# A change to a kernel

A Trainium2 kernel in raw Bass. Each change is traced through the code before it is run; then its result is given, and at the end why.

## The inputs

The reference program's inputs, by name, type and shape:

~~~text
x: float32 [4, 256, 256]
cond_2048: float32 [4, 256]
L0_cond_W_emb: float32 [256, 512]
L0_cond_b_emb: float32 [512]
L0_cond_g_norm: float32 [256]
L0_cond_W_qkv: float32 [256, 768]
L0_cond_g_q: float32 [16]
L0_cond_g_k: float32 [16]
L0_cond_W_out: float32 [256, 256]
L0_attn_W_qkv: float32 [256, 768]
L0_attn_W_out: float32 [256, 256]
L0_attn_b_out: float32 [256]
L0_ffn_w_gate: float32 [256, 1024]
L0_ffn_w_up: float32 [256, 1024]
L0_ffn_w_down: float32 [1024, 256]
L1_cond_W_ih: float32 [256, 768]
L1_cond_W_hh: float32 [256, 768]
L1_cond_b_ih: float32 [768]
L1_cond_b_hh: float32 [768]
L1_attn_w_qkv: float32 [256, 768]
L1_attn_w_o: float32 [256, 256]
L1_cond2_rms_weight: float32 [256]
L1_cond2_Wk: float32 [256, 256]
L1_cond2_Wo: float32 [256, 256]
L1_cond2_ln_gamma: float32 [256]
L1_cond2_ln_beta: float32 [256]
L1_ffn_Wr: float32 [256, 1]
L1_ffn_br: float32 [1]
L1_ffn_W1: float32 [256, 1024]
L1_ffn_b1: float32 [1024]
L1_ffn_W2: float32 [1024, 256]
L1_ffn_b2: float32 [256]
~~~

## The kernel

This version passes the check below. Parts that the changes do not touch are left out, as marked.

~~~python
from contextlib import ExitStack
import numpy as np
import concourse.bass as bass
from concourse import mybir
ALU = mybir.AluOpType
ACT = mybir.ActivationFunctionType
AX = mybir.AxisListType
F32 = mybir.dt.float32
BF16 = mybir.dt.bfloat16
I32 = mybir.dt.int32
RMAX = bass.bass_isa.ReduceOp.max
P = 128
B, S, D = 4, 256, 256
NH, HD = 16, 16
KC = D // P
ST = S // P
TOK = B * S
NT = TOK // P
FF = 1024
FC = FF // P
HC = NH * 32 // P
NBLK = 8
TOPK = S // 8
FP8_MAX = 448.0
EXP_BITS = 0x7F800000
C_ID = 0
C_TIE = C_ID + P
C_CAUS = C_TIE + ST * S
C_SLOT = C_CAUS + P
C_PART = C_SLOT + P
C_BASE = C_PART + KC
C_ROT = C_BASE + NT
C_ALL = C_ROT + ST * 2 * 2 * HD
# ... lines 34 to 53 left out
def build(nc, d, out):
    ctx = ExitStack()
    with ctx:
        def sb(name, shape, dt=F32):
            return ctx.enter_context(nc.sbuf_tensor(name, shape, dt))
        def psum(name, shape=(P, 512), dt=F32):
            return ctx.enter_context(nc.psum_tensor(name, list(shape), dt))
        def sem(name):
            return ctx.enter_context(nc.semaphore(name))
        cst = sb("cst", [P, C_ALL])
        w_emb = sb("w_emb", [P, KC, 2 * D])
        w_qkv1 = sb("w_qkv1", [P, KC, 3 * D])
        w_out1 = sb("w_out1", [P, KC, D])
        w_qkv2 = sb("w_qkv2", [P, KC, 3 * D])
# ... lines 68 to 79 stand in the diff
        g_norm = sb("g_norm", [P, KC])
        g_qk = sb("g_qk", [P, 2, HD])
        b_out2 = sb("b_out2", [P, KC])
        b_rz = sb("b_rz", [P, 2, 2 * D])
        b_n = sb("b_n", [P, KC])
        bhn = sb("bhn", [P, KC, 32])
        xT = sb("xT", [P, KC, TOK])
        big = sb("big", [P, NT, 3 * D])
        x_tok = big[:, :, 0:D]
        xr_tok = big[:, :, D:2 * D]
# ... lines 90 to 99 stand in the diff
            lhs = " ".join(names)
            return work[:, at:at + n].rearrange(f"p ({lhs}) -> p {lhs}", **dict(zip(names, shape)))
        aT = sb("aT", [P, KC, S])
        oT = sb("oT", [P, KC, S])
        yT = sb("yT", [P, KC, S])
# ... lines 105 to 110 left out
        qkp = sb("qkp", [P, ST, 2 * NH, 32])
# ... lines 112 to 114 left out
        probs_b = sb("probs_b", [P, 4, 512])
# ... lines 116 to 124 left out
        banks8 = psum("banks8", (P, 8 * 512))
        bank = [banks8[:, 512 * k:512 * (k + 1)] for k in range(8)]
        pS, pT, pO, pM = bank[0:2], bank[2:4], bank[4], bank[5:8]
        pSQ, pSK, pQR, pOV = pM, pS, pT[0], (pT[1], pO)
        ident = cst[:, C_ID:C_ID + P]
# ... lines 130 to 143 left out
        zero8 = sb("zero8", [P, ST, 4])
        nraw = sb("nraw", [P, ST, NH])
# ... lines 146 to 171 stand in the diff
        pre_n = sb("pre_n", [P, 16])
        zz = sb("zz", [P, 192])
        signs = sb("signs", [P, 2])
        nzh = sb("nzh", [P, 24])
        ld_x = sem("ld_x")
        ld_c = sem("ld_c")
        ld_w1 = sem("ld_w1")
        rd_pe, rd_act, rd_dve, rd_pool = sem("rd_pe"), sem("rd_act"), sem("rd_dve"), sem("rd_pool")
        dve_step, act_step, pool_step = sem("dve_step"), sem("act_step"), sem("pool_step")
# ... lines 181 to 187 left out
        s_o, s_ot, s_otc, s_proj, s_y, s_qkv2, s_qkv2c = (sem(n) for n in ("s_o", "s_ot", "s_otc", "s_proj", "s_y", "s_qkv2", "s_qkv2c"))
        s_out = sem("s_out")
        s_ptr, s_ptc, s_over = sem("s_ptr"), sem("s_ptc"), sem("s_over")
# ... lines 191 to 199 stand in the diff
        (f_wt, f_wtc, f_x3, f_x3c, f_keys, f_ks, f_kms, f_kr, f_score, f_srow, f_sh, f_aexp, f_att, f_attb, f_attd, f_proj, f_projc,
         f_yT, f_y, f_var, f_rs8, f_dg, f_lb, f_lx, f_sel, f_wrow, f_fx, f_fxc, f_selT, f_selTc, f_h1, f_wsh, f_wexp, f_tw, f_twc,
         f_gelu, f_ol, f_xw, f_sc, f_out) = (sem("f_" + n) for n in (
# ... lines 203 to 209 left out
        LD_F, LD_B = 11, 7
# ... lines 211 to 218 stand in the diff
        ks, kscr, xw = (work[:, 4096 + D * n:4096 + D * (n + 1)] for n in range(3))
        fxT = part(4096 + 3 * D, KC, P)
# ... lines 221 to 231 left out
        def next_round(eng, n):
            for s in (rd_pe, rd_act, rd_dve, rd_pool):
                eng.wait_ge(s, n)
        def end_round(eng, last, n, rd):
            eng.wait_ge(last, n)
            eng.sem_inc(rd, 1)
        def keep_warm(n, bank):
            for _ in range(n):
                nc.tensor.matmul(bank[:, :], zero16[:, 0:P], zero16[:, :], start=True, stop=True, skip_group_check=True)
        def attn_pe(pe, base, i, causal=False, form=None, LEAD=8, ahead=None):
            n0, g0 = (i + base) * NH, (i + base) * (NH // 4)
# ... lines 243 to 274 left out
            def rows(g):
                if form is None:
                    pe.wait_ge(s_max, n0 + (4 * g + 4))
                else:
                    pe.wait_ge(s_split, i * (NH // 4) + (g + 1))
                for t in range(ST):
                    mm = nc.tensor.transpose(view(pQR)[:, t * P:(t + 1) * P], qkp[:, t, 4 * g:4 * g + 4, :].rearrange("p h e -> p (h e)"),
                                             ident if form is None else ident16[:, :])
                mm.then_inc(s_qr, 1)
# ... lines 284 to 462 left out
        class Chain:
            def __init__(self, eng, s, n0=0):
                self.eng, self.s, self.n0, self.n = eng, s, n0, 0
            def done(self, ins):
                self.n += 1
                ins.then_inc(self.s, 1)
                self.eng.wait_ge(self.s, self.n0 + self.n)
# ... lines 470 to 514 left out
        def phase2_dve(v, n1):
# ... lines 516 to 541 left out
            with v.Fori(0, B) as i:
                N = 5
# ... lines 544 to 552 left out
                for c in range(KC):
                    ch.done(nc.vector.scalar_tensor_tensor(xT[:, c, bass.ds(i * S, S)], pT[1][:, c * S:(c + 1) * S], b_out2[:, c:c + 1],
                                                           xT[:, c, bass.ds(i * S, S)], ALU.add, ALU.add))
                v.sem_inc(rd_dve, 1)
# ... lines 557 to 686 stand in the diff
            return h_ring[:, h_at(t):h_at(t) + 24].rearrange("p (b x) -> p b x", b=B)[:, :, 3 * c + 2]
        def blocks(a, e, w=2):
# ... lines 689 to 709 stand in the diff
                    for j in range(4):
                        mm = nc.tensor.matmul(bank[32 * j:32 * j + B, 0:64], h_col(t, c),
# ... lines 712 to 775 stand in the diff
                nc.scalar.activation(gate_z[:, :], bank_z[:, 0:64], ACT.Sigmoid, scale=-1.0).then_inc(g_sz, 1)
                if t + 1 < S:
                    seed_r(t + 1)
                act.wait_ge(g_pn, t + 1)
# ... lines 780 to 818 stand in the diff
                nc.vector.memset(a[:, :], 0.0).then_inc(g_zero, 1)
            v.wait_ge(g_zero, 5)
            for n in range(2):
# ... lines 822 to 828 stand in the diff
            v.wait_ge(g_zero, 9)
            v.sem_inc(g_h, 1)
# ... lines 831 to 840 stand in the diff
                if t == 0:
                    v.wait_ge(g_nd, 1)
                nc.vector.transpose(blocks(npair[:, 16 * (t % RING):16 * (t % RING) + 128], 0), bank_n[:, 0:64].rearrange("p (m n) -> p m n", m=KC)).then_inc(g_tn, 1)
                v.wait_ge(g_sr, t + 1)
# ... lines 845 to 850 left out
                v.wait_ge(g_th, t + 1)
                v.wait_ge(g_tz, t + 1)
# ... lines 853 to 865 stand in the diff
                    pe.wait_ge(s_stage3, n)
                for o, w0, w1 in ((pM[t][:, :], 0, 2 * D), (pM[2][:, t * D:(t + 1) * D], 2 * D, 3 * D)):
# ... lines 868 to 885 left out
        def phase5_act(act):
            next_round(act, 14)
            with act.Fori(0, B) as i:
# ... lines 889 to 893 left out
                nc.scalar.copy(oT[:, :, :].rearrange("p a b -> p (a b)"), pT[0][:, :]).then_inc(s_otc, 1)
                end_round(act, s_otc, i + 9, rd_act)
# ... lines 896 to 907 stand in the diff
            heads = lambda a: a.rearrange("p (n h e) -> p n h e", n=2, e=HD)
            def rotate(ch, n, tiles):
                if 0 in tiles:
                    ch.done(nc.vector.memset(qkp[:, :, 0:NH, HD], 0.0))
                for t in tiles:
# ... lines 913 to 915 left out
                    src, a, b = heads(pM[t][:, :]), heads(tmp[:, t, :]), heads(sq[:, t, :])
# ... lines 917 to 924 left out
            with v.Fori(0, B) as i:
                N = 5
# ... lines 927 to 1137 left out
        def _(sp):
# ... lines 1139 to 1160 left out
            with nc.allow_non_contiguous_dma(reason="small vectors by partition"):
                sp.dma_start(b_n[:, :], cols(d["L1_cond_b_ih"][2 * D:3 * D])).then_inc(ld_b, 16)
                sp.dma_start(b1[:, :], cols(d["L1_ffn_b1"])).then_inc(ld_f, 16)
            for t, a in ((rmsw, d["L1_cond2_rms_weight"]), (qrow, d["cond_2048"][1, :]), (gamma, d["L1_cond2_ln_gamma"]),
                         (beta, d["L1_cond2_ln_beta"]), (wr, d["L1_ffn_Wr"].rearrange("a b -> (a b)")), (b2, d["L1_ffn_b2"]),
# ... lines 1166 to 1180 stand in the diff
                for b in range(B):
# ... lines 1182 to 1187 stand in the diff
            for n in range(4):
                sp.wait_ge(f_out, n + 1)
                sp.dma_start(o_d[:, 2 * n:2 * n + 2, :], lx[:, 2 * n:2 * n + 2, :]).then_inc(s_out, 16)
            sp.wait_ge(s_out, 16 * 4)
        @block.tensor
        def _(pe):
# ... lines 1194 to 1202 left out
            for n in range(8):
                src, c, hf = (x_tok, xr_tok)[n // 4], n // 2 % 2, n % 2
# ... lines 1205 to 1283 left out
        def _(pool):
# ... lines 1285 to 1287 left out
            nc.gpsimd.tensor_tensor(rstd[:, :], nrm[:, 0, 0:NT], half[:, 0:NT], ALU.pow).then_inc(s_rstd, 1)
# ... lines 1289 to 1294 stand in the diff
                nc.gpsimd.tensor_copy(aT[:, :, :], xnT[:, :, bass.ds(nxt * S, S)]).then_inc(s_stage, 1)
                end_round(pool, s_stage, i + 2, rd_pool)
            phase2_pool(pool)
        @block.vector
        def _(v):
# ... lines 1300 to 1352 left out
            chain.done(nc.vector.tensor_tensor(wt1[:, :, :], ix[:, :, :], x0[:, :, :], ALU.subtract))
            chain.done(nc.vector.tensor_scalar(wt0[:, :, :], wt1[:, :, :], -1.0, 1.0, ALU.mult, ALU.add))
# ... lines 1355 to 1360 stand in the diff
            with v.Fori(0, B) as i:
                N = 9
# ... lines 1363 to 1398 left out
~~~

## The check

Each version is built for the chip and then run in the instruction-level simulator with its race detector on. The run must end, and the outputs must be finite and agree with the reference within bounds. A version can fail by a data race, a semaphore race, a deadlock, NaN or inf, wrong values, a read of memory that it has not written, or a refusal by the build. The simulator fills memory that was never written with NaN and refuses most reads of bytes that still belong to an earlier tile. The race detector takes semaphore waits and drains, with what follows from them, as order. Queue order serves between TensorE's matmuls and transposes, except in the row-tile case below; on another engine it does not order a compute instruction's write after an earlier compute instruction's read, whatever the distance. It also counts as data races, when nothing orders them, two engines on one PSUM bank and 32-partition quadrant, reads included; two matmuls from different row tiles of one tiling mode into one bank and quadrant; and two Pool instructions in which different Q7 cores both read or both write the same 16 partitions, the cores being counted from each operand's start partition. A wait on an engine's compute instruction covers its earlier compute instructions. Most reads of SBUF or PSUM bytes last written under another tensor's name are refused, padding included.

## Change 1, to the kernel above

~~~diff
--- before.py
+++ after.py
@@ -68,12 +68,14 @@
         w_out2 = sb("w_out2", [P, KC, D])
         w_gate = sb("w_gate", [P, KC, FF])
         shared = sb("shared", [P, 4 * HC * S])
-        w_up = shared[:, 0:KC * FF].rearrange("p (c n) -> p c n", c=KC)
+        w_kt = shared[:, 0:KC * FF].rearrange("p (c n) -> p c n", c=KC)
         w_down = shared[:, KC * FF:].rearrange("p (c n) -> p c n", c=FC)
         kz = [shared[:, j * HC * S:(j + 1) * HC * S].rearrange("p (c n) -> p c n", c=HC) for j in range(4)]
         w_ih = sb("w_ih", [P, KC, 3 * D])
         w_hh = w_qkv2[:, :, :].rearrange("p k (g n) -> p k g n", g=3)
         w_qkv3 = w_qkv1
+        up_flat = w_qkv1[:, :, :].rearrange("p k n -> p (k n)")
+        w_up = [up_flat[:, 512 * n:512 * (n + 1)] for n in range(3)] + [w_out1[:, :, :].rearrange("p k n -> p (k n)")]
         w_out3 = sb("w_out3", [P, KC, D])
         condT = sb("condT", [P, KC, B])
         b_emb = sb("b_emb", [P, 4])
@@ -90,10 +92,15 @@
         big_flat = big[:, :, :].rearrange("p a b -> p (a b)")
         g_tok = [big_flat[:, 4096 + 512 * k:4608 + 512 * k] for k in range(2)]
         xnT = sb("xnT", [P, KC, TOK])
-        hist = xnT[:, :, :].rearrange("p c (b t) -> p (c b) t", b=B)
+        RING, TILE, TILES, G2_DMAS = 64, 32, S // 32, 16
+        xn_flat = xnT[:, :, :].rearrange("p c n -> p (c n)")
+        hist = xn_flat.rearrange("p (t c b u) -> p t c b u", t=TILES, c=KC, b=B)
+        xg = xn_flat.rearrange("p (t c n) -> p t c n", t=TILES, c=KC)
+        grids = sb("grids", [P, 4 * B * S])
+        grid, x0, wt0, wt1 = (grids[:, B * S * n:B * S * (n + 1)].rearrange("p (b s) -> p b s", b=B) for n in range(4))
         work = sb("work", [P, 6144])
         npair = work[:, 4096:5248]
-        g_row = [a.rearrange("p (u g n) -> p u g n", u=32, g=2) for a in (big_flat[:, 0:4096], work[:, 0:4096])]
+        g_row = [a.rearrange("p (u g n) -> p u g n", u=32, g=2) for a in (big_flat[:, 0:4096], grids[:, :])]
         def part(at, *shape):
             n = int(np.prod(shape))
             names = "abc"[:len(shape)]
@@ -146,26 +153,18 @@
         zero16 = sb("zero16", [P, 512], BF16)
         later16 = sb("later16", [P, P], BF16)
         rinv2 = sb("rinv2", [P, ST, NH])
-        grid = sb("grid", [P, B, S])
         ix = grid
-        x0 = sb("x0", [P, B, S])
-        wt0 = sb("wt0", [P, B, S])
-        wt1 = sb("wt1", [P, B, S])
         ix1 = grid
-        gmat = oT
-        gm1 = yT
-        sg = [part(512 * k, 512) for k in range(2)]
-        hid = part(1024, FF)
+        hid, sgm, kept = (work[:, FF * n:FF * (n + 1)] for n in range(3))
+        keptT = part(3 * FF, FC, P)
         win = sb("win", [P, FF // 4, 4], BF16)
         c1p = sb("c1p", [P, FF // 4, 5], BF16)
         c2p = sb("c2p", [P, FF // 4, 2], BF16)
         c3p = sb("c3p", [P, FF // 4, 1], BF16)
-        kept = [part(2048 + FF * k, FF) for k in range(2)]
-        keptT = part(4096, FC, S)
-        h_abs = probs_b[:, 0:2, :].rearrange("p a b -> p (a b)")
-        bias_rz = sb("bias_rz", [P, 2 * D])
-        RING, TILE, TILES = 64, 32, S // 32
+        bias_rz = b_rz[:, 0, :]
         h_ring = sb("h_ring", [P, 24 * (RING + 1)])
+        gmats = [a.rearrange("p (k s) -> p k s", k=KC) for a in (w_emb[:, 0, :], w_emb[:, 1, :], h_ring[:, 0:512], h_ring[:, 512:1024])]
+        gm1 = h_ring[:, 1024:1536].rearrange("p (k s) -> p k s", k=KC)
         gate_r = sb("gate_r", [P, 64])
         gate_z = sb("gate_z", [P, 64])
         zr = sb("zr", [P, 16])
@@ -191,9 +190,9 @@
         s_rinv, s_rinv2, s_split = sem("s_rinv"), sem("s_rinv2"), sem("s_split")
         ld_b, ld_ud, ld_w2 = sem("ld_b"), sem("ld_ud"), sem("ld_w2")
         s_am, s_gmax, s_v8 = sem("s_am"), sem("s_gmax"), sem("s_v8")
-        s_gm, s_xg, s_xgc, s_gu, s_silu, s_hm, s_hs, s_hst, s_hstc, s_down, s_x2 = (sem(n) for n in (
-            "s_gm", "s_xg", "s_xgc", "s_gu", "s_silu", "s_hm", "s_hs", "s_hst", "s_hstc", "s_down", "s_x2"))
-        ld_hh, ld_w3, ld_f, g_zero = sem("ld_hh"), sem("ld_w3"), sem("ld_f"), sem("g_zero")
+        (e_grid, e_gm, e_xg, e_xgc, e_gate, e_up, e_sig, e_gc, e_uc, e_hid, e_kept, e_tr, e_trc, e_dn, e_x2, p_step, gm_step) = (sem("e_" + n) for n in (
+            "grid gm xg xgc gate up sig gc uc hid kept tr trc dn x2 pstep gmstep").split())
+        ld_hh, ld_w3, ld_f, g_zero, g_zero5 = sem("ld_hh"), sem("ld_w3"), sem("ld_f"), sem("g_zero"), sem("g_zero5")
         s_stage3, s_qkv3 = sem("s_stage3"), sem("s_qkv3")
         g_h, g_hist, g_rm, g_nm, g_zm, g_tr, g_tn, g_tz, g_sr, g_sz, g_th, g_pn, g_zh, g_gi, g_ni, g_gd, g_nd, g_act, g_g2, g_sdr, g_sdn, g_sdz, g_open, g_row0 = (sem("g_" + n) for n in (
             "h hist rm nm zm tr tn tz sr sz th pn zh gi ni gd nd act g2 sdr sdn sdz open row0").split())
@@ -211,8 +210,8 @@
         wk = w_emb[:, 0, :].rearrange("p (c n) -> p c n", c=KC)
         wo = w_emb[:, 1, :].rearrange("p (c n) -> p c n", c=KC)
         w_1, w_2 = w_gate, w_down
-        wkT = w_up[:, 0, 0:2 * D].rearrange("p (c n) -> p c n", c=KC)
-        woT = w_up[:, 0, 2 * D:4 * D].rearrange("p (c n) -> p c n", c=KC)
+        wkT = w_kt[:, 0, 0:2 * D].rearrange("p (c n) -> p c n", c=KC)
+        woT = w_kt[:, 0, 2 * D:4 * D].rearrange("p (c n) -> p c n", c=KC)
         ycT = xnT
         x3, ln, lx = (big[:, :, n * D:(n + 1) * D] for n in range(3))
         dg, sel, selT, h1T = (part(1024 * n, NT, P) for n in range(4))
@@ -557,130 +556,8 @@
                 assert ch.n == N, ch.n
             n2 = chain.n0 + chain.n + B * N
             phase3_dve(v, n2)
-        def phase3_pe(pe):
-            def resample(n, b0):
-                pe.wait_ge(s_gm, n)
-                for m in range(KC):
-                    for k in range(KC):
-                        mm = nc.tensor.matmul(pT[1][:, m * S:(m + 1) * S], gmat[:, k, m * P:(m + 1) * P], xT[:, k, b0],
-                                              start=(k == 0), stop=(k == KC - 1), skip_group_check=True)
-                mm.then_inc(s_xg, 1)
-            next_round(pe, 9)
-            resample(1, slice(0, S))
-            pe.wait_ge(ld_ud, 16 * 2)
-            with pe.Fori(0, B) as i:
-                nxt = pe.snap(((i + 1) % B) * S)
-                pe.wait_ge(s_xgc, i + 1)
-                pe.wait_ge(rd_act, i + 9)
-                for t in range(ST):
-                    for n in range(2):
-                        u = 2 * t + n
-                        if u >= 2:
-                            pe.wait_ge(s_silu, i * 4 + (u - 1))
-                            pe.wait_ge(s_hm, i * 4 + (u - 1))
-                        for bank, w in ((pS[n], w_gate), (pT[n], w_up)):
-                            for k in range(KC):
-                                mm = nc.tensor.matmul(bank[:, :], aT[:, k, t * P:(t + 1) * P], w[:, k, n * 512:(n + 1) * 512],
-                                                      start=(k == 0), stop=(k == KC - 1))
-                        mm.then_inc(s_gu, 1)
-                def by_hidden(t):
-                    for c in range(FC):
-                        mm = nc.tensor.transpose(pM[1 + c // 4][:, (c % 4) * P:(c % 4 + 1) * P], kept[t][:, c * P:(c + 1) * P], ident)
-                    mm.then_inc(s_hst, 1)
-                def down(t):
-                    pe.wait_ge(s_hstc, i * 2 + (t + 1))
-                    for m in range(KC):
-                        for c in range(FC):
-                            mm = nc.tensor.matmul((pM[0], pO)[t][:, m * P:(m + 1) * P], w_down[:, c, m * P:(m + 1) * P],
-                                                  keptT[:, c, t * P:(t + 1) * P], start=(c == 0), stop=(c == FC - 1), skip_group_check=True)
-                    mm.then_inc(s_down, 1)
-                keep_warm(8, pM[1])
-                pe.wait_ge(s_hs, i * 2 + 1)
-                pe.wait_ge(s_hm, i * 4 + 4)
-                by_hidden(0)
-                resample(i + 2, bass.ds(nxt, S))
-                down(0)
-                pe.wait_ge(s_hs, i * 2 + 2)
-                by_hidden(1)
-                down(1)
-                end_round(pe, s_down, i * 2 + 2, rd_pe)
-            gru_pe(pe)
-        def phase3_act(act):
-            act.wait_ge(ld_b, 16 * LD_B)
-            next_round(act, 9)
-            with act.Fori(0, B) as i:
-                for u in range(4):
-                    act.wait_ge(s_gu, i * 4 + (u + 1))
-                    if u >= 2:
-                        act.wait_ge(s_hm, i * 4 + (u - 1))
-                    nc.scalar.activation(sg[u % 2], pS[u % 2][:, :], ACT.Silu).then_inc(s_silu, 1)
-                for t in range(ST):
-                    act.wait_ge(s_hst, i * 2 + (t + 1))
-                    for b in range(2):
-                        a = nc.scalar.copy(keptT[:, 4 * b:4 * b + 4, t * P:(t + 1) * P], pM[1 + b][:, :].rearrange("p (c s) -> p c s", c=4))
-                    a.then_inc(s_hstc, 1)
-                end_round(act, s_hstc, i * 2 + 2, rd_act)
-            gru_act(act)
-        def phase3_pool(pool):
-            with pool.Fori(0, B) as i:
-                next_round(pool, i + 9)
-                pool.sem_inc(rd_pool, 1)
-            gru_pool(pool)
-        def phase3_dve(v, n2):
-            chain = Chain(v, dve_step, n2)
-            v.wait_ge(ld_b, 16 * LD_B)
-            chain.done(nc.vector.tensor_tensor(bias_rz[:, :], b_rz[:, 0, :], b_rz[:, 1, :], ALU.add))
-            quad = lambda a: a.rearrange("p (g e) -> p g e", e=4)
-            def resampling(ch, b):
-                for k in range(KC):
-                    for dst, idx, w in ((gmat, x0, wt0), (gm1, ix1, wt1)):
-                        a = nc.vector.scalar_tensor_tensor(dst[:, k:k + 1, :], idx[:, b, :], cst[:, C_PART + k:C_PART + k + 1],
-                                                           w[:, b, :], ALU.is_equal, ALU.mult)
-                ch.done(a)
-                nc.vector.tensor_tensor(gmat[:, :, :], gmat[:, :, :], gm1[:, :, :], ALU.add).then_inc(s_gm, 1)
-            def resampled(n):
-                v.wait_ge(s_xg, n)
-                nc.vector.tensor_copy(aT[:, :, :].rearrange("p a b -> p (a b)"), pT[1][:, :]).then_inc(s_xgc, 1)
-            next_round(v, 9)
-            resampling(chain, slice(0, 1))
-            resampled(1)
-            with v.Fori(0, B) as i:
-                N = 11
-                ch = Chain(v, dve_step, i * N + chain.n0 + chain.n)
-                nxt = v.snap((i + 1) % B)
-                resampling(ch, bass.ds(nxt, 1))
-                for t in range(ST):
-                    for n in range(2):
-                        u = 2 * t + n
-                        v.wait_ge(s_silu, i * 4 + (u + 1))
-                        nc.vector.tensor_tensor(hid[:, n * 512:(n + 1) * 512], sg[n], pT[n][:, :], ALU.mult).then_inc(s_hm, 1)
-                    v.wait_ge(s_hm, i * 4 + (2 * t + 2))
-                    ab = h_abs
-                    ch.done(nc.vector.tensor_scalar(ab.bitcast(I32), hid.bitcast(I32), 0x7FFFFFFF, None, ALU.bitwise_and))
-                    a4, h4 = quad(ab), quad(hid)
-                    nc.vector.tensor_tensor(c1p[:, :, 1:4], a4[:, :, 0:3], a4[:, :, 1:4], ALU.is_ge)
-                    nc.vector.tensor_tensor(c2p[:, :, :], a4[:, :, 0:2], a4[:, :, 2:4], ALU.is_ge)
-                    ch.done(nc.vector.tensor_tensor(c3p[:, :, :], a4[:, :, 0:1], a4[:, :, 3:4], ALU.is_ge))
-                    ch.done(nc.vector.tensor_tensor(win[:, :, :], c1p[:, :, 1:5], c1p[:, :, 0:4], ALU.subtract))
-                    nc.vector.tensor_tensor(win[:, :, 0:2], win[:, :, 0:2], c2p[:, :, :], ALU.add)
-                    ch.done(nc.vector.tensor_tensor(win[:, :, 2:4], win[:, :, 2:4], c2p[:, :, :], ALU.subtract))
-                    nc.vector.tensor_tensor(win[:, :, 0:1], win[:, :, 0:1], c3p[:, :, :], ALU.add)
-                    ch.done(nc.vector.tensor_tensor(win[:, :, 3:4], win[:, :, 3:4], c3p[:, :, :], ALU.subtract))
-                    for e in range(4):
-                        a = nc.vector.scalar_tensor_tensor(quad(kept[t])[:, :, e:e + 1], win[:, :, e:e + 1], float(2 - e), h4[:, :, e:e + 1],
-                                                           ALU.is_ge, ALU.mult)
-                    a.then_inc(s_hs, 1)
-                    v.wait_ge(s_hs, i * 2 + (t + 1))
-                for t in range(ST):
-                    v.wait_ge(s_down, i * 2 + (t + 1))
-                    nc.vector.tensor_tensor(xT[:, :, bass.ds(i * S + t * P, P)], (pM[0], pO)[t][:, 0:2 * P].rearrange("p (c s) -> p c s", c=KC),
-                                            xT[:, :, bass.ds(i * S + t * P, P)], ALU.add).then_inc(s_x2, 1)
-                    if t == 0:
-                        resampled(i + 2)
-                end_round(v, s_x2, i * 2 + 2, rd_dve)
-                assert ch.n == N, ch.n
-            gru_dve(v, chain.n0 + chain.n + B * N)
-        bank_r, bank_n, bank_z, bank_g, bank_i = pS[0], pS[1], pT[0], pT[1], pO
+        bank_r, bank_n, bank_z = pS[0], pS[1], pT[0]
+        bank_a, bank_b, bank_c, bank_d, bank_e = pT[1], pO, pM[0], pM[1], pM[2]
         def h_at(t):
             return 24 * (0 if t == 0 else 1 + (t - 1) % RING)
         def h_col(t, c):
@@ -689,21 +566,64 @@
             return a.rearrange("p (r m x) -> p m r x", r=32, m=KC, x=w)[:, :, :, e]
         def every(a, e, w=2):
             return a.rearrange("p (x e) -> p x e", e=w)[:, :, e]
-        def gru_pe(pe):
+        def of_tile(a, tile):
+            return a.rearrange("p (b s) -> p b s", b=B)[:, :, tile * TILE:(tile + 1) * TILE]
+        def by_token(a):
+            return a.rearrange("p (b u) -> p b u", b=B)
+        def phase3_pe(pe):
+            def resample(b):
+                pe.wait_ge(e_gm, b + 1)
+                if b >= 2:
+                    pe.wait_ge(e_xgc, b - 1)
+                for m in range(KC):
+                    for k in range(KC):
+                        mm = nc.tensor.matmul((bank_c, bank_d)[b % 2][:, m * S:(m + 1) * S], gmats[b][:, k, m * P:(m + 1) * P], xT[:, k, b * S:(b + 1) * S],
+                                              start=(k == 0), stop=(k == KC - 1), skip_group_check=True)
+                mm.then_inc(e_xg, 1)
+            def hidden_in(tile, n, up, ks=range(KC)):
+                if 0 in ks:
+                    if tile and (n, up) == (0, 0):
+                        pe.wait_ge(e_trc, 2 * tile)
+                    if tile and (n, up) == (1, 0):
+                        pe.wait_ge(e_x2, 2 * tile)
+                    if tile and (n, up) == (1, 1):
+                        pe.wait_ge(g_nd, tile)
+                bank = ((bank_c, bank_d), (bank_e, bank_b))[n][up]
+                for k in ks:
+                    mm = nc.tensor.matmul(bank[:, :], xg[:, tile, k, :], w_gate[:, k, n * 512:(n + 1) * 512] if not up else w_up[2 * k + n],
+                                          start=(k == 0), stop=(k == KC - 1), skip_group_check=True)
+                    if k == KC - 1:
+                        mm.then_inc((e_gate, e_up)[up], 1)
+            def by_hidden(tile, n):
+                pe.wait_ge(e_kept, 2 * tile + n + 1)
+                for c in range(4):
+                    mm = nc.tensor.transpose((bank_c, bank_d)[n][:, c * P:(c + 1) * P], kept[:, 512 * n + c * P:512 * n + (c + 1) * P], ident)
+                mm.then_inc(e_tr, 1)
+            def down(tile, m, cs=range(FC)):
+                if 0 in cs:
+                    pe.wait_ge(e_trc, 2 * tile + 2)
+                for c in cs:
+                    mm = nc.tensor.matmul(bank_e[:, m * P:(m + 1) * P], w_down[:, c, m * P:(m + 1) * P], keptT[:, c, :],
+                                          start=(c == 0), stop=(c == FC - 1), skip_group_check=True)
+                if FC - 1 in cs:
+                    mm.then_inc(e_dn, 1)
             def rows_in(tile, k):
+                if k == 0:
+                    pe.wait_ge(e_x2, 2 * tile + 2)
+                    if tile:
+                        pe.wait_ge(g_gd, 4 * tile)
                 for b in range(B):
                     at = b * S + tile * TILE
-                    mm = nc.tensor.matmul(bank_g[32 * b:32 * b + 32, :], xT[:, k, at:at + TILE], w_ih[:, k, 0:2 * D],
+                    mm = nc.tensor.matmul(bank_a[32 * b:32 * b + 32, :], xT[:, k, at:at + TILE], w_ih[:, k, 0:2 * D],
                                           start=(k == 0), stop=(k == KC - 1), skip_group_check=True)
                 if k == KC - 1:
                     mm.then_inc(g_gi, 1)
-            def cols_in(tile, m):
-                for k in range(KC):
-                    mm = nc.tensor.matmul(bank_i[:, m * P:(m + 1) * P], w_ih[:, k, 2 * D + m * P:2 * D + (m + 1) * P],
-                                          xT[:, k, :].rearrange("p (b s) -> p b s", b=B)[:, :, tile * TILE:(tile + 1) * TILE],
-                                          start=(k == 0), stop=(k == KC - 1), skip_group_check=True)
-                if m == KC - 1:
-                    mm.then_inc(g_ni, 1)
+            def cols_in(tile):
+                for m in range(KC):
+                    for k in range(KC):
+                        mm = nc.tensor.matmul(bank_b[:, m * P:(m + 1) * P], w_ih[:, k, 2 * D + m * P:2 * D + (m + 1) * P], of_tile(xT[:, k, :], tile),
+                                              start=(k == 0), stop=(k == KC - 1), skip_group_check=True)
+                mm.then_inc(g_ni, 1)
             def gate(t, bank, g, seed, done):
                 pe.wait_ge(seed, t + 1)
                 for c in range(KC):
@@ -712,64 +632,116 @@
                                               w_hh[:, c, g, :].rearrange("p (m n) -> p m n", m=KC)[:, :, 32 * j:32 * j + 32],
                                               start=False, stop=(c == KC - 1), skip_group_check=True)
                 mm.then_inc(done, 1)
-            next_round(pe, 13)
+            next_round(pe, 9)
+            for b in range(B):
+                resample(b)
+            pe.wait_ge(ld_ud, 16 * 5)
+            pe.wait_ge(e_xgc, B)
+            for n in range(2):
+                for up in range(2):
+                    hidden_in(0, n, up)
             for bank in (bank_r, bank_n, bank_z):
                 mm = nc.tensor.matmul(bank[:, 0:64], zero16[:, 0:P], zero16[:, 0:64], start=True, stop=True, skip_group_check=True)
             mm.then_inc(g_open, 1)
-            pe.wait_ge(ld_hh, 16)
+            keep_warm(6, bank_a)
+            for n in range(2):
+                by_hidden(0, n)
+            for m in range(KC):
+                down(0, m)
             for k in range(KC):
                 rows_in(0, k)
-            for m in range(KC):
-                cols_in(0, m)
+            cols_in(0)
+            for n in range(2):
+                for up in range(2):
+                    hidden_in(1, n, up)
+            pe.wait_ge(ld_hh, 16)
             for t in range(S):
                 tile, u = divmod(t, TILE)
                 pe.wait_ge(g_h, t + 1)
                 gate(t, bank_r, 0, g_sdr, g_rm)
                 gate(t, bank_n, 2, g_sdn, g_nm)
                 gate(t, bank_z, 1, g_sdz, g_zm)
-                if tile + 1 < TILES and u in (2, 4):
-                    if u == 2 and tile:
-                        pe.wait_ge(g_gd, 4 * tile + 4)
-                    rows_in(tile + 1, u // 2 - 1)
-                elif tile + 1 < TILES and u in (6, 8):
-                    if u == 6:
-                        pe.wait_ge(g_nd, tile + 1)
-                    cols_in(tile + 1, u // 2 - 3)
+                if u in (8, 9) and tile + 1 < TILES:
+                    by_hidden(tile + 1, u - 8)
+                elif u in (11, 12, 13, 14) and tile + 1 < TILES:
+                    down(tile + 1, (u - 11) // 2, range(4 * ((u - 11) % 2), 4 * ((u - 11) % 2) + 4))
+                elif u in (16, 17) and tile + 1 < TILES:
+                    rows_in(tile + 1, u - 16)
+                elif u == 18 and tile + 1 < TILES:
+                    cols_in(tile + 1)
+                elif u in range(19, 27) and tile + 2 < TILES:
+                    hidden_in(tile + 2, (u - 19) // 4, (u - 19) // 2 % 2, [(u - 19) % 2])
                 else:
-                    keep_warm(1, pM[2])
-            end_round(pe, g_zm, S, rd_pe)
+                    keep_warm(1, bank_a)
+            pe.wait_ge(g_zm, S)
+            pe.sem_inc(rd_pe, 5)
             phase5_pe(pe)
-        def gru_act(act):
+        def phase3_act(act):
+            def regather(b):
+                act.wait_ge(e_xg, b + 1)
+                return nc.scalar.copy(xg[:, :, :, TILE * b:TILE * (b + 1)].rearrange("p t m u -> p m t u"),
+                                      (bank_c, bank_d)[b % 2][:, :].rearrange("p (m t u) -> p m t u", m=KC, t=TILES)).then_inc(e_xgc, 1)
+            def gate_sigmoid(tile, n):
+                act.wait_ge(e_gate, 2 * tile + n + 1)
+                if tile:
+                    act.wait_ge(e_kept, 2 * tile - 1 + n)
+                nc.scalar.activation(sgm[:, 512 * n:512 * (n + 1)], (bank_c, bank_e)[n][:, :], ACT.Sigmoid).then_inc(e_sig, 1)
+            def gate_copy(tile, n):
+                nc.scalar.copy(hid[:, 512 * n:512 * (n + 1)], (bank_c, bank_e)[n][:, :]).then_inc(e_gc, 1)
+            def up_copy(tile, n):
+                act.wait_ge(e_up, 2 * tile + n + 1)
+                if tile:
+                    act.wait_ge(e_tr, 2 * tile - 1 + n)
+                nc.scalar.copy(kept[:, 512 * n:512 * (n + 1)], (bank_d, bank_b)[n][:, :]).then_inc(e_uc, 1)
+            def by_hidden_out(tile, n):
+                act.wait_ge(e_tr, 2 * tile + n + 1)
+                if tile:
+                    act.wait_ge(e_dn, 2 * tile)
+                nc.scalar.copy(keptT[:, 4 * n:4 * n + 4, :].rearrange("p c s -> p (c s)"), (bank_c, bank_d)[n][:, :]).then_inc(e_trc, 1)
             def cols_out(tile, m):
+                if m == 0:
+                    act.wait_ge(g_ni, tile + 1)
                 dst = npair[:, 16 * TILE * (tile % 2):16 * TILE * (tile % 2 + 1)].rearrange("p (u b x) -> p b u x", b=B, x=4)[:, :, :, 2 * m + 1]
-                return nc.scalar.activation(dst, bank_i[:, m * P:(m + 1) * P].rearrange("p (b u) -> p b u", b=B),
-                                            ACT.Identity, bias=b_n[:, m:m + 1])
-            def seed(t, bank, rows, done):
+                a = nc.scalar.activation(dst, by_token(bank_b[:, m * P:(m + 1) * P]), ACT.Identity, bias=b_n[:, m:m + 1])
+                if m == KC - 1:
+                    a.then_inc(g_nd, 1)
+            def seed(bank, rows, done):
                 return nc.scalar.copy(bank[:, 0:64], rows).then_inc(done, 1)
             def seed_r(t):
                 if t % TILE == 0:
-                    act.wait_ge(g_g2, 256 * (t // TILE + 1))
-                seed(t, bank_r, g_row[t // TILE % 2][:, t % TILE, 0, :], g_sdr)
+                    act.wait_ge(g_g2, G2_DMAS * 16 * (t // TILE + 1))
+                seed(bank_r, g_row[t // TILE % 2][:, t % TILE, 0, :], g_sdr)
             def seed_nz(t):
-                seed(t, bank_n, bhn[:, :, :].rearrange("p m n -> p (m n)"), g_sdn)
+                seed(bank_n, bhn[:, :, :].rearrange("p m n -> p (m n)"), g_sdn)
                 if t:
                     act.wait_ge(g_sz, t)
-                seed(t, bank_z, g_row[t // TILE % 2][:, t % TILE, 1, :], g_sdz)
-            next_round(act, 13)
+                seed(bank_z, g_row[t // TILE % 2][:, t % TILE, 1, :], g_sdz)
+            act.wait_ge(ld_b, 16 * LD_B)
+            next_round(act, 9)
+            for b in range(B):
+                regather(b)
+            for n in range(2):
+                gate_sigmoid(0, n)
+                gate_copy(0, n)
+                up_copy(0, n)
+            for n in range(2):
+                by_hidden_out(0, n)
+            for m in range(KC):
+                cols_out(0, m)
+            for n in range(2):
+                gate_sigmoid(1, n)
+                gate_copy(1, n)
+                up_copy(1, n)
             act.wait_ge(g_zero, 9)
-            nc.scalar.activation(every(zr[:, :], 1), every(zr[:, :], 0), ACT.Sigmoid).then_inc(g_act, 1)
-            act.wait_ge(g_act, 1)
-            act.wait_ge(g_ni, 1)
-            for m in range(KC):
-                a = cols_out(0, m)
-            a.then_inc(g_nd, 1)
             act.wait_ge(g_open, 1)
             seed_r(0)
             seed_nz(0)
+            act.sem_inc(g_act, 1)
             for t in range(S):
                 tile, u = divmod(t, TILE)
                 act.wait_ge(g_tr, t + 1)
-                nc.scalar.activation(zr[:, :].rearrange("p (b c e) -> p c b e", b=B, c=KC)[:, :, :, 1], gate_r[:, :].rearrange("p (c x) -> p c x", c=KC)[:, :, 0:B], ACT.Sigmoid).then_inc(g_sr, 1)
+                nc.scalar.activation(zr[:, :].rearrange("p (b c e) -> p c b e", b=B, c=KC)[:, :, :, 1],
+                                     gate_r[:, :].rearrange("p (c x) -> p c x", c=KC)[:, :, 0:B], ACT.Sigmoid).then_inc(g_sr, 1)
                 act.wait_ge(g_zm, t + 1)
                 if t:
                     act.wait_ge(g_tz, t)
@@ -780,39 +752,110 @@
                 nc.scalar.activation(every(nzh[:, :], 0, 3), every(pre_n[:, :], 1), ACT.Tanh, scale=-1.0).then_inc(g_th, 1)
                 if t + 1 < S:
                     seed_nz(t + 1)
-                if tile + 1 < TILES and u in (12, 14):
-                    if u == 12:
-                        act.wait_ge(g_ni, tile + 2)
-                    a = cols_out(tile + 1, u // 2 - 6)
-                    if u == 14:
-                        a.then_inc(g_nd, 1)
-            end_round(act, g_th, S, rd_act)
+                if u in (9, 10) and tile + 1 < TILES:
+                    by_hidden_out(tile + 1, u - 9)
+                elif u in (19, 20) and tile + 1 < TILES:
+                    cols_out(tile + 1, u - 19)
+                elif u in (21, 25) and tile + 2 < TILES:
+                    gate_sigmoid(tile + 2, (u - 21) // 4)
+                elif u in (22, 26) and tile + 2 < TILES:
+                    gate_copy(tile + 2, (u - 22) // 4)
+                elif u in (23, 27) and tile + 2 < TILES:
+                    up_copy(tile + 2, (u - 23) // 4)
+            act.wait_ge(g_th, S)
+            act.sem_inc(rd_act, 5)
             phase5_act(act)
-        def gru_pool(pool):
-            next_round(pool, 13)
-            nc.gpsimd.memset(shared[:, :], 0.0).then_inc(g_hist, 1)
-            nc.gpsimd.memset(qkp[:, :, :, :], 0.0).then_inc(g_hist, 1)
-            pool.wait_ge(g_hist, 2)
-            nc.gpsimd.memset(qkp[:, :, NH:2 * NH, HD], 1.0).then_inc(g_hist, 1)
-            pool.wait_ge(g_hist, 3)
-            for tile in range(TILES):
-                pool.wait_ge(g_h, TILE * (tile + 1) + 1)
-                at = h_at(TILE * tile + 1)
-                src = h_ring[:, at:at + 24 * TILE].rearrange("p (u b c e) -> p c b u e", b=B, c=KC, e=3)[:, :, :, :, 2]
-                for c in range(KC):
-                    a = nc.gpsimd.tensor_copy(hist[:, B * c:B * (c + 1), TILE * tile:TILE * (tile + 1)], src[:, c])
-                a.then_inc(g_hist, 1)
-            end_round(pool, g_hist, 3 + TILES, rd_pool)
+        quad = lambda a: a.rearrange("p (g e) -> p g e", e=4)
+        def multiplied(eng, op, chain, tile, n):
+            h, s, k = (a[:, 512 * n:512 * (n + 1)] for a in (hid, sgm, kept))
+            eng.wait_ge(e_gc, 2 * tile + n + 1)
+            chain.done(op.tensor_tensor(h, h, s, ALU.mult))
+            eng.wait_ge(e_uc, 2 * tile + n + 1)
+            op.tensor_tensor(h, h, k, ALU.mult).then_inc(e_hid, 1)
+        def pruned(eng, chain, tile, n):
+            op = nc.vector
+            h, ab, k = (a[:, 512 * n:512 * (n + 1)] for a in (hid, sgm, kept))
+            one, two, three, w = (a[:, P * n:P * (n + 1), :] for a in (c1p, c2p, c3p, win))
+            eng.wait_ge(e_hid, 2 * tile + n + 1)
+            chain.done(op.tensor_scalar(ab.bitcast(I32), h.bitcast(I32), 0x7FFFFFFF, None, ALU.bitwise_and))
+            a4, h4 = quad(ab), quad(h)
+            op.tensor_tensor(one[:, :, 1:4], a4[:, :, 0:3], a4[:, :, 1:4], ALU.is_ge)
+            op.tensor_tensor(two, a4[:, :, 0:2], a4[:, :, 2:4], ALU.is_ge)
+            chain.done(op.tensor_tensor(three, a4[:, :, 0:1], a4[:, :, 3:4], ALU.is_ge))
+            chain.done(op.tensor_tensor(w, one[:, :, 1:5], one[:, :, 0:4], ALU.subtract))
+            op.tensor_tensor(w[:, :, 0:2], w[:, :, 0:2], two, ALU.add)
+            chain.done(op.tensor_tensor(w[:, :, 2:4], w[:, :, 2:4], two, ALU.subtract))
+            op.tensor_tensor(w[:, :, 0:1], w[:, :, 0:1], three, ALU.add)
+            chain.done(op.tensor_tensor(w[:, :, 3:4], w[:, :, 3:4], three, ALU.subtract))
+            for e in range(4):
+                a = op.scalar_tensor_tensor(quad(k)[:, :, e:e + 1], w[:, :, e:e + 1], float(2 - e), h4[:, :, e:e + 1], ALU.is_ge, ALU.mult)
+            a.then_inc(e_kept, 1)
+        def pruned_pool(pool, chain, tile, n):
+            op = nc.gpsimd
+            h, ab, k = (a[:, 512 * n:512 * (n + 1)] for a in (hid, sgm, kept))
+            h4, a4, k4 = quad(h), quad(ab), quad(k)
+            one, two, three, w = (a[:, P * n:P * (n + 1), :] for a in (c1p, c2p, c3p, win))
+            pool.wait_ge(e_hid, 2 * tile + n + 1)
+            chain.done(op.tensor_scalar(ab, h, 0.0, 2.0, ALU.is_ge, ALU.mult))
+            chain.done(op.tensor_tensor(ab, ab, h, ALU.mult))
+            chain.done(op.tensor_tensor(ab, ab, h, ALU.subtract))
+            for dst, lo, hi in ((one[:, :, 1:4], a4[:, :, 0:3], a4[:, :, 1:4]), (two, a4[:, :, 0:2], a4[:, :, 2:4]), (three, a4[:, :, 0:1], a4[:, :, 3:4])):
+                e = dst.shape[2]
+                chain.done(op.tensor_tensor(k4[:, :, 0:e], lo, hi, ALU.subtract))
+                chain.done(op.tensor_scalar(dst, k4[:, :, 0:e], 0.0, None, ALU.is_ge))
+            chain.done(op.tensor_tensor(w, one[:, :, 1:5], one[:, :, 0:4], ALU.subtract))
+            op.tensor_tensor(w[:, :, 0:2], w[:, :, 0:2], two, ALU.add)
+            chain.done(op.tensor_tensor(w[:, :, 2:4], w[:, :, 2:4], two, ALU.subtract))
+            op.tensor_tensor(w[:, :, 0:1], w[:, :, 0:1], three, ALU.add)
+            chain.done(op.tensor_tensor(w[:, :, 3:4], w[:, :, 3:4], three, ALU.subtract))
+            for e in range(4):
+                a = op.tensor_scalar(k4[:, :, e:e + 1], w[:, :, e:e + 1], float(2 - e), None, ALU.is_ge)
+            chain.done(a)
+            op.tensor_tensor(k, k, h, ALU.mult).then_inc(e_kept, 1)
+        def phase3_pool(pool):
+            chain = Chain(pool, p_step)
+            pool.wait_ge(e_kept, 2)
+            for tile in range(-1, TILES):
+                if tile + 2 < TILES:
+                    for n in range(2):
+                        multiplied(pool, nc.gpsimd, chain, tile + 2, n)
+                        pruned_pool(pool, chain, tile + 2, n)
+                if tile == TILES - 1:
+                    pool.wait_ge(e_dn, 2 * TILES)
+                    nc.gpsimd.memset(shared[:, :], 0.0).then_inc(g_zero5, 1)
+                    nc.gpsimd.memset(qkp[:, :, :, :], 0.0).then_inc(g_zero5, 1)
+                    pool.wait_ge(g_zero5, 2)
+                    nc.gpsimd.memset(qkp[:, :, NH:2 * NH, HD], 1.0).then_inc(g_zero5, 1)
+                    pool.wait_ge(g_zero5, 3)
+                if tile >= 0:
+                    pool.wait_ge(g_h, TILE * (tile + 1) + 1)
+                    at = h_at(TILE * tile + 1)
+                    src = h_ring[:, at:at + 24 * TILE].rearrange("p (u b c e) -> p c b u e", b=B, c=KC, e=3)[:, :, :, :, 2]
+                    for c in range(KC):
+                        a = nc.gpsimd.tensor_copy(hist[:, tile, c, :, :], src[:, c])
+                    a.then_inc(g_hist, 1)
+            pool.wait_ge(g_hist, TILES)
+            pool.sem_inc(rd_pool, 5)
             phase5_pool(pool)
-        def gru_dve(v, n3):
+        def phase3_dve(v, n2):
+            chain = Chain(v, dve_step, n2)
+            def grown(tile, m):
+                v.wait_ge(e_dn, 2 * tile + m + 1)
+                nc.vector.tensor_tensor(of_tile(xT[:, m, :], tile), by_token(bank_e[:, m * P:(m + 1) * P]),
+                                        of_tile(xT[:, m, :], tile), ALU.add).then_inc(e_x2, 1)
             def rows_out(tile, n):
-                return nc.vector.tensor_tensor(g_tok[tile % 2][:, P * n:P * (n + 1)], bank_g[:, P * n:P * (n + 1)],
+                if n == 0:
+                    v.wait_ge(g_gi, tile + 1)
+                return nc.vector.tensor_tensor(g_tok[tile % 2][:, P * n:P * (n + 1)], bank_a[:, P * n:P * (n + 1)],
                                                bias_rz[:, P * n:P * (n + 1)], ALU.add).then_inc(g_gd, 1)
             def keep_h(t):
                 h = every(h_ring[:, h_at(t):h_at(t) + 24], 2, 3)
                 return nc.vector.tensor_tensor(nzh[:, :].rearrange("p (x e) -> p x e", e=3)[:, :, 1:3], h.unsqueeze(2).broadcast_to([P, 8, 2]),
                                                signs[:, :].unsqueeze(1).broadcast_to([P, 8, 2]), ALU.mult).then_inc(g_zh, 1)
-            next_round(v, 13)
+            v.wait_ge(ld_b, 16 * LD_B)
+            next_round(v, 9)
+            chain.done(nc.vector.tensor_tensor(bias_rz, b_rz[:, 0, :], b_rz[:, 1, :], ALU.add))
+            v.wait_ge(e_xg, B)
             for a in g_row:
                 nc.vector.memset(a[:, :, :, :], 0.0).then_inc(g_row0, 1)
             for a in (h_ring, gate_r, zr, pre_n, zz):
@@ -822,7 +865,11 @@
                 nc.vector.memset(signs[:, n:n + 1], 1.0 - 2 * n).then_inc(g_zero, 1)
             nc.vector.memset(every(zz[:, :], 1, 3), 1.0).then_inc(g_zero, 1)
             nc.vector.tensor_copy(h_ring[:, 0:24].rearrange("p (b c e) -> p c b e", b=B, c=KC)[:, :, :, 2], condT[:, :, :]).then_inc(g_zero, 1)
-            v.wait_ge(g_gi, 1)
+            for n in range(2):
+                multiplied(v, nc.vector, chain, 0, n)
+                pruned(v, chain, 0, n)
+            for m in range(KC):
+                grown(0, m)
             for n in range(4):
                 rows_out(0, n)
             v.wait_ge(g_act, 1)
@@ -831,10 +878,10 @@
             keep_h(0)
             for t in range(S):
                 tile, u = divmod(t, TILE)
-                if tile + 1 < TILES and u in (8, 10, 12, 14):
-                    if u == 8:
-                        v.wait_ge(g_gi, tile + 2)
-                    rows_out(tile + 1, u // 2 - 4)
+                if u in (13, 15) and tile + 1 < TILES:
+                    grown(tile + 1, (u - 13) // 2)
+                elif u in (18, 19, 20, 21) and tile + 1 < TILES:
+                    rows_out(tile + 1, u - 18)
                 v.wait_ge(g_rm, t + 1)
                 nc.vector.transpose(gate_r[:, :], bank_r[:, 0:64]).then_inc(g_tr, 1)
                 v.wait_ge(g_nm, t + 1)
@@ -853,13 +900,14 @@
                 if t == 0:
                     v.wait_ge(g_zh, 1)
                 if u == 0 and tile >= 2:
-                    v.wait_ge(g_hist, 3 + tile - 1)
+                    v.wait_ge(g_hist, tile - 1)
                 nc.vector.tensor_tensor_scan(h_ring[:, h_at(t + 1):h_at(t + 1) + 24], zz[:, 0:24], nzh[:, :], 0.0, ALU.mult, ALU.subtract).then_inc(g_h, 1)
                 if t + 1 < S:
                     v.wait_ge(g_h, t + 2)
                     keep_h(t + 1)
-            end_round(v, g_h, S + 1, rd_dve)
-            phase5_dve(v, n3)
+            v.wait_ge(g_h, S + 1)
+            v.sem_inc(rd_dve, 5)
+            phase5_dve(v, chain.n0 + chain.n)
         def phase5_pe(pe):
             def project(n, t):
                 if t == 0:
@@ -896,12 +944,15 @@
             phase6_act(act)
         def phase5_pool(pool):
             next_round(pool, 14)
-            by_batch = hist[:, :, :].rearrange("p (c b) t -> p c b t", c=KC)
-            nc.gpsimd.tensor_copy(aT[:, :, :].unsqueeze(2), by_batch[:, :, 0:1, :]).then_inc(s_stage3, 1)
+            def staged(b):
+                for c in range(KC):
+                    a = nc.gpsimd.tensor_copy(aT[:, c, :].rearrange("p (t o u) -> p t o u", t=TILES, o=1), hist[:, :, c, b, :])
+                a.then_inc(s_stage3, 1)
+            staged(slice(0, 1))
             with pool.Fori(0, B) as i:
                 nxt = pool.snap((i + 1) % B)
                 pool.wait_ge(s_qkv3, i * 2 + 2)
-                nc.gpsimd.tensor_copy(aT[:, :, :].unsqueeze(2), by_batch[:, :, bass.ds(nxt, 1), :]).then_inc(s_stage3, 1)
+                staged(bass.ds(nxt, 1))
                 end_round(pool, s_stage3, i + 2, rd_pool)
             phase6_pool(pool)
         def phase5_dve(v, n3):
@@ -1166,15 +1217,14 @@
                          (brc[:, :], d["L1_ffn_br"])):
                 sp.dma_start(t, a.partition_broadcast(P)).then_inc(ld_f, 16)
             next_round(sp, 5)
+            sp.dma_start(w_down, rows(d["L0_ffn_w_down"])).then_inc(ld_ud, 16)
+            for k in range(KC):
+                for n in range(2):
+                    sp.dma_start(w_up[2 * k + n], d["L0_ffn_w_up"][k * P:(k + 1) * P, n * 512:(n + 1) * 512]).then_inc(ld_ud, 16)
             sp.dma_start(w_hh[:, :, :, :].rearrange("p k g n -> p k (g n)"), rows(d["L1_cond_W_hh"])).then_inc(ld_hh, 16)
-            sp.dma_start(w_qkv3[:, :, :], rows(d["L1_attn_w_qkv"])).then_inc(ld_w3, 16)
+            sp.wait_ge(e_xg, B)
             sp.dma_start(wk, rows(d["L1_cond2_Wk"])).then_inc(ld_f, 16)
             sp.dma_start(wo, rows(d["L1_cond2_Wo"])).then_inc(ld_f, 16)
-            next_round(sp, 9)
-            sp.dma_start(w_up, rows(d["L0_ffn_w_up"])).then_inc(ld_ud, 16)
-            sp.dma_start(w_down, rows(d["L0_ffn_w_down"])).then_inc(ld_ud, 16)
-            next_round(sp, 13)
-            sp.dma_start(w_1[:, :, :], rows(d["L1_ffn_W1"])).then_inc(ld_f, 16)
             sp.wait_ge(g_row0, 2)
             for tile in range(TILES):
                 sp.wait_ge(g_gd, 4 * tile + 4)
@@ -1182,6 +1232,10 @@
                     for j in range(4):
                         sp.dma_start(g_row[tile % 2][32 * j + b:32 * j + b + 1, :, :, :].rearrange("p u g (m n) -> p u (g m) n", m=KC),
                                      g_tok[tile % 2][32 * b:32 * b + 32, :].rearrange("u (g n) -> u g n", g=4)[:, :, 32 * j:32 * j + 32]).then_inc(g_g2, 16)
+            sp.wait_ge(e_gate, 2 * TILES)
+            sp.wait_ge(e_up, 2 * TILES)
+            sp.dma_start(w_1[:, :, :], rows(d["L1_ffn_W1"])).then_inc(ld_f, 16)
+            sp.dma_start(w_qkv3[:, :, :], rows(d["L1_attn_w_qkv"])).then_inc(ld_w3, 16)
             next_round(sp, 18)
             sp.dma_start(w_2[:, :, :], rows(d["L1_ffn_W2"])).then_inc(ld_w2, 16)
             o_d = out.rearrange("b (t p) d -> p (b t) d", p=P)
@@ -1289,6 +1343,18 @@
             nc.gpsimd.memset(amax[:, :, :], 0.0).then_inc(rd_pool, 1)
             next_round(pool, 1)
             nc.gpsimd.tensor_copy(aT[:, :, :], xnT[:, :, 0:S]).then_inc(s_stage, 1)
+            pool.wait_ge(e_grid, 1)
+            ch = Chain(pool, gm_step)
+            for b in range(B):
+                for dst, idx, w in ((gmats[b], x0, wt0), (gm1, ix1, wt1)):
+                    for k in range(KC):
+                        a = nc.gpsimd.tensor_scalar(dst[:, k, :], idx[:, b, :], cst[:, C_PART + k:C_PART + k + 1], None, ALU.is_equal)
+                    ch.done(a)
+                    for k in range(KC):
+                        a = nc.gpsimd.tensor_tensor(dst[:, k, :], dst[:, k, :], w[:, b, :], ALU.mult)
+                    ch.done(a)
+                nc.gpsimd.tensor_tensor(gmats[b], gmats[b], gm1, ALU.add).then_inc(e_gm, 1)
+                pool.wait_ge(e_gm, b + 1)
             with pool.Fori(0, B) as i:
                 nxt = pool.snap((i + 1) % B)
                 pool.wait_ge(s_qkv, i * 2 + 2)
@@ -1355,6 +1421,7 @@
             chain.done(nc.vector.tensor_scalar(ix1[:, :, :], x0[:, :, :], 1.0, 0.0, ALU.add, ALU.max))
             chain.done(nc.vector.tensor_scalar(ix1[:, :, :], ix1[:, :, :], float(D - 1), None, ALU.min))
             chain.done(nc.vector.tensor_scalar(x0[:, :, :], x0[:, :, :], 0.0, float(D - 1), ALU.max, ALU.min))
+            v.sem_inc(e_grid, 1)
             next_round(v, 1)
             mean_squares(chain, 1)
             normalise(chain, 1)
~~~

### Trace

1. The diff, hunk by hunk.
- Weights: `w_up` becomes four 512-column slices of `w_qkv1` and `w_out1`; `w_kt` takes its old view of `shared`.
- Views: `hist` is re-laid by tile, `xg` aliases `xnT`, and `grids` merges `grid`, `x0`, `wt0`, `wt1` and serves as `g_row[1]`.
- FFN buffers: `hid`, `sgm`, `kept`, `keptT` lie in `work`; `gmats` and `gm1` lie in `w_emb` and `h_ring`; `bias_rz` is `b_rz[:, 0, :]`.
- Semaphores: an `e_*` family plus `g_zero5`.
- Phase 3: the FFN loop is fused with the GRU per 32-token tile. Banks are a=pT[1], b=pO, c=pM[0], d=pM[1], e=pM[2]; the round counters rise by 5 at the end.
- Phase 5 pool: staging uses the new `hist`.
- SP: loads are reordered, and `ld_ud` counts 5 DMAs.
- Pool prologue: it builds `gmats` after `e_grid`.

2. Sizes. `w_qkv1` holds 2*768 = 1536 = 3*512 columns and `w_out1` holds 512, so four slices fit. `h_ring` holds 24*65 = 1560 columns and `gm1` ends at 1536. `grids` holds 4096, as 32*2*64 needs. In `work`, `keptT` ends at 4096, where `npair` begins. All fit.

3. Are `gmats` and the grids overwritten too early? DVE runs `v.wait_ge(e_xg, B)` before the memsets of `g_row` and `h_ring`. `e_xg` = 4 follows PE's `pe.wait_ge(e_gm, b + 1)` for b=3, and therefore Pool's last reads of `x0`, `wt0`, `wt1` and `gm1`. SP has the same wait before loading `wk` and `wo` over `w_emb`. Inside the builder, `ch.done(a)` separates compare from multiply, and `pool.wait_ge(e_gm, b + 1)` protects `gm1`. Ordered.

4. Is `w_down` loaded into `shared[:, 2048:]` too early, after round 5 instead of round 9? Whether phase 2 attention touches `kz[2]` or `kz[3]` is in left-out lines; no finding can rest there.

5. Counters. The old rounds went from 9 through four FFN rounds to 13, and the GRU gave 14. Adding 5 gives 14, which phase 5 waits for. `ld_ud` receives 1+4 = 5 DMAs, and PE waits for 16*5. `ld_f` still gets `wk`, `wo` and `w_1`. These agree.

6. Hidden activations. Could ACT overwrite `hid` for tile 1 while DVE prunes tile 0? `gate_sigmoid(1, n)` waits for `e_kept` >= 1+n, the last write of `pruned(v, chain, 0, n)`. `up_copy(1, n)` waits for `e_tr` >= 1+n, so the transposes of `kept` are over. Pool begins with `pool.wait_ge(e_kept, 2)`, so the two incrementers of `e_hid` and `e_kept` do not overlap. In `pruned_pool`, 2*(h>=0)*h-h is |h|, and `k4` serves as scratch only after the `e_hid` wait. The masks match those of the DVE form.

7. `xg` against `hist`: Pool writes `hist[:, tile]`, the bytes of `xg[:, tile]`. For tile 1 and later, its own wait on `e_uc` = 2*tile+2 follows ACT's wait on `e_up`, hence PE's last read. For tile 0 the `e_kept` wait carries the same chain through DVE.

8. Banks c, d and b. `hidden_in(1, 0, 0)` waits for `e_trc` >= 2, so both transposed halves have left c and d. `hidden_in(1, 1, 1)` waits for `g_nd` >= 1, so `cols_out(0)` has left b. `by_hidden(0, 0)` waits for `e_kept` >= 1, after `gate_copy(0, 0)` read c. `cols_out` reads nothing until `g_ni`, which comes after both halves of `cols_in`. These three banks change hands cleanly.

9. Bank e: does anything keep PE's second half away from DVE's first read? PE at the start runs
`for m in range(KC):` / `down(0, m)`.
`down(0, 0)` waits for `e_trc` >= 2, writes `bank_e[:, 0:128]` with 8 matmuls, and the last increments `e_dn` to 1. `down(0, 1)` follows at once: its only wait is again `e_trc` >= 2, already met. It writes `bank_e[:, 128:256]` and makes `e_dn` 2.
DVE runs `grown(0, 0)`: `v.wait_ge(e_dn, 2 * tile + m + 1)` is a wait for 1. It then reads `by_token(bank_e[:, 0:128])`. The read needs only the first half, and nothing makes PE hold the second until `e_x2` rises; `rows_in(0, 0)`, which waits for `e_x2` >= 2, comes later in PE's queue.
So PE writes and DVE reads pM[2] over all 128 partitions without order. Disjoint columns do not help: the Trainium skill's PSUM page says any two engines on one bank and quadrant at once collide, whether or not they touch the same bytes. The old code put its two `down` results in pM[0] and pO.

10. Does the step loop repeat it? In tile 0, PE places `down(1, 0)` at u=11 and 12 and `down(1, 1)` at u=13 and 14. DVE calls `grown(1, 0)` at the head of u=13, before its `g_rm` wait and after the scan that raised `g_h` to 14. PE at u=13 waits for `g_h` >= 14 and for ACT's seeds, then issues `down(1, 1)`'s first four matmuls. The `g_h` increment precedes `grown(1, 0)`, so it orders nothing against that read. `seed_r(13)` follows step 12's work, and `seed_nz(13)` follows that step's tanh; neither waits for the `grown` of u=13. The same pair is open in each later tile.

11. Bank a: can `keep_warm(1, bank_a)` meet a live projection? For tiles 0 to 5, u=18 is `cols_in` and u=19 to 26 are `hidden_in`, so bank a rests while `rows_out` reads it at u=18 to 21. At u=27, PE's `g_h` wait is past those reads.
At tile 6, `tile + 2 < TILES` is 8 < 8, false. `rows_in(7, 1)` ends at u=17, and at u=19 PE takes the `else` branch, zeroing all 512 columns after its gates. DVE reads `rows_out(7, 1)` at u=19, `rows_out(7, 2)` at u=20 and `rows_out(7, 3)` at u=21. The u=20 read comes after DVE's u=19 `v.wait_ge(g_rm, t + 1)`, which does not cover the later `keep_warm`, so this is a second unordered pair, and the last gate rows can also read zeros and give wrong values.

12. Remaining points. `bias_rz` is added in place on equal access patterns and waited through `chain.done`. `w_1` loads after `e_gate` and `e_up` reach 16, past PE's last read of `w_gate`; `w_qkv3` then replaces `w_up`. `shared` is cleared after `e_dn` = 16, past the last read of `w_down`.

13. Weighing. Step 9 is met first, in the startup of phase 3, and holds on every schedule, since no semaphore path joins `grown(0, 0)` to `down(0, 1)`. Step 11's fault is met later, at tile 6, and would also disturb values, but the detector has the bank e pair before then. The forecast is a data race as a PSUM bank conflict on pM[2] between TensorE and VectorE.

Verdict before the run: it fails with a data race (chance of passing: 4 in 100).

### Result

The version failed with a data race.

~~~text
PsumBankConflict: PSUM bank conflict (core 0): DVE READ(banks8) and the earlier PE WRITE(banks8) both use PSUM bank 7, partitions 0-31, and nothing orders them: the earlier instruction is PE instruction #1541 and engine DVE is only synchronized with PE instructions through #1533.
Prior Instruction I-993 :  PE Matmult out=[dt.float32@banks8_set+3712:[[4096, 128], [1, 128]]] in=[dt.float32@work_set+3968:[[6144, 128], [1, 128]], dt.float32@shared_set+3968:[[4096, 128], [1, 128]]] start_tensor_calc=False stop_tensor_calc=True tile_size=(128, 128) tile_position=(0, 0)  update:S[e_dn]++1
Current Instruction I-14154 : DVE TensorTensor wait:S[e_dn]>=1 out=[dt.float32@xT_set:[[2048, 128], [256, 4], [1, 32]]] in=[dt.float32@banks8_set+3584:[[4096, 128], [1, 128]], dt.float32@xT_set:[[2048, 128], [256, 4], [1, 32]]] op=AluOpType.add  update:S[e_x2]++1
~~~

## Trying a fix

Step 9 names this pair: PE Matmult I-993, last of `down(0, 1)` (#1541), writes bank 7; DVE TensorTensor I-14154, in `grown(0, 0)`, waits `e_dn`>=1 and knows PE only through #1533. Steps 10 and 11 name the later slips, mended too.

~~~diff
--- before.py
+++ after.py
@@ -672,5 +672,5 @@
                 elif u in range(19, 27) and tile + 2 < TILES:
                     hidden_in(tile + 2, (u - 19) // 4, (u - 19) // 2 % 2, [(u - 19) % 2])
-                else:
+                elif u not in (19, 20, 21):
                     keep_warm(1, bank_a)
             pe.wait_ge(g_zm, S)
@@ -841,5 +841,5 @@
             chain = Chain(v, dve_step, n2)
             def grown(tile, m):
-                v.wait_ge(e_dn, 2 * tile + m + 1)
+                v.wait_ge(e_dn, 2 * tile + 2)
                 nc.vector.tensor_tensor(of_tile(xT[:, m, :], tile), by_token(bank_e[:, m * P:(m + 1) * P]),
                                         of_tile(xT[:, m, :], tile), ALU.add).then_inc(e_x2, 1)
@@ -879,6 +879,6 @@
             for t in range(S):
                 tile, u = divmod(t, TILE)
-                if u in (13, 15) and tile + 1 < TILES:
-                    grown(tile + 1, (u - 13) // 2)
+                if u in (15, 16) and tile + 1 < TILES:
+                    grown(tile + 1, u - 15)
                 elif u in (18, 19, 20, 21) and tile + 1 < TILES:
                     rows_out(tile + 1, u - 18)
~~~

Both halves of `bank_e` are written before DVE reads either. Left at u=13, that wait would deadlock, because PE issues the last half at u=14 after `g_h`; u=15 and 16 still precede `rows_in` on PE's u=16. At tile 6, bank a rests until u=22, whose `g_h` wait covers every `rows_out`. The remaining risk is a later fault in the pipeline or left-out lines; a pass is likelier. Chance of passing: 77 in 100.

The patched version passed the check.

The pass confirms the patched version as a whole: it runs to the end without the conflict or a deadlock. The patch cures the fault and keeps the per-tile fusion. It gives up the overlap of `grown(tile, 0)` with `down(tile, 1)`, and three `keep_warm` calls in tile 7 that no `rows_out` needed removed. No run tested the `keep_warm` hunk alone, and the patched version was not run on a chip.

## Why change 1 failed

The deciding rule is in the check and on the Trainium skill's PSUM page: two engines must not touch one bank and 32-partition quadrant at once, whichever bytes they use. Before the change the two `down` results lay in `pM[0]` and `pO`, so the read of one never met the writing of the other.

A chip would be exposed too: that page measures collisions giving error 1004 and wrong read data. This kernel on a chip: not run.

The trace in hindsight. The forecast was right, by the right cause, and step 9 decided it. Step 10's later pairs and step 11's `keep_warm` at tile 6 were not reached by the failing run; the code bears both out, though step 10's "each later tile" stops at tile 6, since tile 7 issues no `down`. The patched version removes them too. Step 4 rested on left-out lines. The patch leaves those loads unchanged and passes, which settles that doubt for the check, not for a chip.

To carry over. When a change puts two separately signalled matmul groups into separate columns of one PSUM bank and 32-partition quadrant, check that the reader of the first group waits for the second group, or that the second group waits for that read, since disjoint columns give no protection.
